# A change to a kernel

A Trainium2 kernel in raw Bass. Each change is traced through the code before it is run; then its result is given, and at the end why.

## The inputs

The reference program's inputs, by name, type and shape:

~~~text
x: float32 [128, 128, 256]
ctx_1024: float32 [128, 128, 256]
L0_attn_W_qkv: float32 [256, 768]
L0_attn_b_qkv: float32 [768]
L0_attn_W_proj: float32 [256, 256]
L0_attn_b_proj: float32 [256]
L0_xattn_Wi_w: float32 [8, 768]
L0_xattn_Wi_b: float32 [8]
L0_xattn_Wf_w: float32 [8, 768]
L0_xattn_Wf_b: float32 [8]
L0_xattn_gn_w: float32 [256]
L0_xattn_gn_b: float32 [256]
L0_ffn_W1: float32 [1024, 256]
L0_ffn_b1: float32 [1024]
L0_ffn_W2: float32 [256, 1024]
L0_ffn_b2: float32 [256]
L0_ffn_scale: float32 []
~~~

## The kernel

This version passes the check below. Parts that the changes do not touch are left out, as marked.

~~~python
from contextlib import ExitStack
import math
import numpy as np
import concourse.bass as bass
from concourse import mybir
F32 = mybir.dt.float32
BF16 = mybir.dt.bfloat16
F32R = mybir.dt.float32r
ACT = mybir.ActivationFunctionType
ALU = mybir.AluOpType
AX_X = mybir.AxisListType.X
P = 128
D = 256
S = 128
G = 4
N = G * S
KD = D // P
DV = D + 4
HID = 1024
H = S // 2
KH = HID // P
# ... lines 22 to 27 left out
SCALE = (D // 16) ** -0.5
# ... lines 29 to 31 left out
ORDER = (0, 2, 4, 6, 1, 3, 5, 7)
# ... lines 33 to 36 left out
class Stage:
# ... lines 38 to 40 left out
    def on(self, it):
        return not isinstance(it, int) or self.first <= it <= self.last
class Counter:
    def __init__(self, handle, stage, per, base):
        self.h, self.stage, self.per, self.base = handle, stage, per, base
    def at(self, it, k):
        if isinstance(it, int) and it < self.stage.first:
            return self.base
        if isinstance(it, int) and it > self.stage.last:
            return self.base + self.stage.steps * self.per
        return it * self.per + (self.base + k - self.stage.first * self.per)
class Chain:
# ... lines 53 to 55 left out
        self.it, self.k = it, 0
    def value(self, k):
        if isinstance(self.it, int):
# ... lines 59 to 70 left out
    def end(self, steps=1):
        assert isinstance(self.it, int) or self.k == self.per, (self.k, self.per)
        self.total += self.k * steps
def build(nc, x, ctx_in, W_qkv, b_qkv, W_proj, b_proj, Wi_w, Wi_b, Wf_w, Wf_b, gn_w, gn_b,
# ... lines 75 to 78 left out
    COMING = Stage(-1, NG - 2)
    SELF = Stage(0, NG - 1)
    CROSS = Stage(1, NG)
    FFN = Stage(2, NG + 1)
    NORMS = Stage(0, NG)
    ctx = ExitStack()
    with ctx:
# ... lines 86 to 90 left out
        def per_step(name, stage, per):
            c = Counter(sem(name), stage, per, 0 if stage is COMING else 1)
            if stage is not COMING:
                opened.append(c)
            return c
        def run(engine, step, chain=None, end=NG - 1):
            for it in range(FIRST_LOOPED):
                step(it)
            with engine.Fori(FIRST_LOOPED, end) as it:
                step(it)
                if chain is not None:
# ... lines 102 to 105 left out
        Awh, Awl = (sb(n, [P, KD, D], F32R) for n in ("Awh", "Awl"))
# ... lines 107 to 115 left out
        b1c = sb("b1c", [P, KH])
# ... lines 117 to 120 left out
        W2f = sb("W2f", [P, KH, D])
# ... lines 122 to 188 left out
        xn1h, xn1l = xn3h, xn3l
        Z = sb("Z", [P, KD, G, 32])
        tok_r = sb("tok_r", [P, S], F32R)
        tok = sb("tok", [P, S], F32R)
        Zo = sb("Zo", [P, KD, 32])
        E = sb("E", [P, 2, P])
        Er = sb("Er", [P, 2, P], F32R)
        Ef = sb("Ef", [P, 2, P], F32R)
        low_t = sb("low_t", [P, 1])
        low_e = sb("low_e", [P, 1])
        T = sb("T", [P, N], F32R)
        Ev = sb("Ev", [P, D])
        gT = sb("gT", [P, N])
        hs_all = sb("hs_all", [P, KH, N])
        ot = sb("ot", [P, G, D])
        stat = sb("stat", [P, 3, G, 6])
        mean, half_gap, ve, lv, rs0, nt, rs = (
            sb(n, [P, 3, G]) for n in ("mean", "half_gap", "ve", "lv", "rs0", "nt", "rs"))
        def bank(name):
            return ctx.enter_context(nc.psum_tensor(name, [P, 512], F32))
        TAB = [bank("TA"), bank("TB")]
        UAB = [bank("UA"), bank("UB")]
        DD = bank("DD")
        QQ = bank("QQ")
# ... lines 213 to 225 stand in the diff
        stage = QKs[:, :, :, :].rearrange("p a b c -> p (a b c)")
        wn = stage[:, 0:1536].rearrange("p (k e) -> p k e", k=KD)
        wT = stage[:, 1536:3072].rearrange("p (w k d) -> p w k d", w=3, k=KD)
        wp = stage[:, 3072:3584].rearrange("p (k o) -> p k o", k=KD)
        bB = stage[:, 3584:4096].rearrange("p (w k n) -> p w k n", w=2, k=KD)
        place = ot[:, 0, :].rearrange("p (t n) -> p t n", t=2)
        bars = ot[:, 1:3, :].rearrange("p a b -> p (a b)")[:, 0:4 * H]
        low = ot[:, 3, 0:P]
        bcol = sb("bcol", [P, 6])
        wgn = Ng[:, 0:2, :].rearrange("p a b -> p (a b)")
        wg3 = xn2T[:, :, :].rearrange("p a b -> p (a b)")[0:16, 0:3 * D]
        bp_b = sc[:, 0:D]
        RAWB = UAB + [PV, GT, DD, QQ] + UAB
        s_load_a = sem("attention_weights_loaded")
        s_load = sem("other_weights_loaded")
        s_gbias = sem("gate_biases_loaded")
        s_ident = sem("ident_made")
        s_zero = sem("zeroed")
        s_idz = sem("ident_step")
        s_set_pe = sem("setup_pe")
        s_set_v = sem("setup_dve")
        s_pre_a = sem("first_log")
        raw_mm = sem("ffn_weights_turned")
        raw_hi = sem("ffn_weights_copied")
        raw_lo = sem("ffn_weights_rest")
# ... lines 251 to 266 left out
        up_mm = per_step("up_mm", FFN, KH)
# ... lines 268 to 285 left out
        sc_ok = per_step("sc_ok", SELF, 1)
        QKs_ok = per_step("QKs_ok", CROSS, 8)
        h_ok = per_step("h_ok", FFN, KH)
# ... lines 289 to 292 left out
        xn1h_ok = per_step("xn1h_ok", COMING, KD)
        xn1l_ok = per_step("xn1l_ok", COMING, KD)
# ... lines 295 to 300 left out
        xf_ok = per_step("xf_ok", FFN, 1)
# ... lines 302 to 322 left out
        x2_ok = per_step("x2_ok", SELF, G)
# ... lines 324 to 326 left out
        ot_ok = per_step("ot_ok", FFN, G)
# ... lines 328 to 346 left out
        def _(sp):
# ... lines 348 to 359 left out
            for c in range(CB):
                load(b1c[64 * (c % 2):64 * (c % 2) + 64, c // 2:KH:2],
# ... lines 362 to 376 left out
            def t_rows(it):
                sp.wait_ge(t_ok.h, t_ok.at(it, 1))
                sp.wait_ge(up_mm.h, up_mm.at(it, 0))
                for b in range(G):
                    sp.dma_start(T[b::8, b * S:(b + 1) * S].bitcast(F32), tok[32 * b:32 * b + 4 * R, :].bitcast(F32))\
# ... lines 382 to 393 left out
            def step(it):
                if SELF.on(it):
                    sp.wait_ge(x2_ok.h, x2_ok.at(it, 0))
# ... lines 397 to 414 left out
                if not isinstance(it, int) or it + 2 < NG:
# ... lines 416 to 418 left out
                if FFN.on(it):
                    sp.wait_ge(ot_ok.h, ot_ok.at(it, G))
# ... lines 421 to 428 left out
        def _(pool):
# ... lines 430 to 488 left out
            pool.memset(T[:, :].bitcast(F32), 0.0)
            pool.memset(gbias[:, :], 0.0).then_inc(s_zero, 1)
            pool.wait_ge(s_set_v, V_BIAS)
            def step(it):
# ... lines 493 to 507 left out
                if CROSS.on(it):
                    pool.wait_ge(y_ok.h, y_ok.at(it, 1))
                    pool.wait_ge(x2_ok.h, x2_ok.at(it, 0))
# ... lines 511 to 523 left out
        def _(act):
            a = a_chain
            def ln_root(which, ready, rooted, it):
                act.wait_ge(ready.h, ready.at(it, 1))
                a.link(act, act.activation(lv[:, which, :], ve[:, which, :], ACT.Ln))
                act.activation(rs0[:, which, :], lv[:, which, :], ACT.Exp, scale=-0.5).then_inc(rooted.h, 1)
            act.preload_act_table_set(EXP_SET)
            act.wait_ge(ve_ok.h, 1)
            act.activation(lv[:, 0, :], ve[:, 0, :], ACT.Ln).then_inc(s_pre_a, 1)
            act.wait_ge(s_pre_a, 1)
            act.activation(rs0[:, 0, :], lv[:, 0, :], ACT.Exp, scale=-0.5).then_inc(rs0_ok.h, 1)
            def evac(it, mm, ok, banks, dst, free):
                for c in range(KD):
                    act.wait_ge(mm.h, mm.at(it, c + 1))
                    if c == 0:
                        for f in free:
                            act.wait_ge(f.h, f.at(it, f.per))
                    act.activation(dst[:, c, :], banks[c][:, :], ACT.Copy).then_inc(ok.h, 1)
            def apply_first(it):
                act.wait_ge(nmr_ok.h, nmr_ok.at(it, 1))
                act.wait_ge(x_loaded.h, x_loaded.at(it, 16))
                act.wait_ge(xn1T_mm.h, xn1T_mm.at(it, 0))
                for b in range(G):
                    ins = act.activation(xn1[:, b, :], xin[:, b, :], ACT.Identity, bias=nmr[:, b:b + 1],
                                         scale=rs[:, 0, b:b + 1])
# ... lines 549 to 554 stand in the diff
            def keep_v(it):
                act.wait_ge(rowterm_ok.h, rowterm_ok.at(it, 1))
                for b in range(G):
                    act.wait_ge(v_mm.h, v_mm.at(it, b + 1))
                    act.activation(V[:, b, :], VB[b][:, 0:DV], ACT.Copy).then_inc(v_ok.h, 1)
            def evac_xn2T(it):
                for c in range(KD):
                    act.wait_ge(xn2T_mm.h, xn2T_mm.at(it, c + 1))
                    if c == 0:
                        act.wait_ge(gate_mm.h, gate_mm.at(it, 0))
                        act.wait_ge(qk_mm.h, qk_mm.at(it, 0))
                    act.activation(xn2T[:, c, :], DB[1 - c][:, :], ACT.Copy).then_inc(xn2T_ok.h, 1)
            def evac_qT(it, m):
                act.wait_ge(qT_mm.h, qT_mm.at(it, m + 1))
                act.wait_ge(score_mm.h, score_mm.at(it, 1))
                act.wait_ge(c_ok.h, c_ok.at(it, 2 * G))
# ... lines 571 to 580 stand in the diff
                    for c in range(KD):
                        act.wait_ge(xn3T_mm.h, xn3T_mm.at(it, c + 1))
                        if c == 0:
                            act.wait_ge(down_mm.h, down_mm.at(it, 0))
                        act.activation(xn3T[:, c, :], (QQ, DD)[c][:, :], ACT.Copy).then_inc(xn3T_ok.h, 1)
                    for c in range(KD):
                        act.activation(xn3h[:, c, :], (QQ, DD)[c][:, :], ACT.Copy).then_inc(xn3h_ok.h, 1)
                if CROSS.on(it):
                    evac_xn2T(it)
                if FFN.on(it):
                    act.wait_ge(x3_ok.h, x3_ok.at(it, 0))
                    act.wait_ge(stored.h, stored.at(it, 0))
                    act.activation(ot[:, :, :], x3[:, :, :], ACT.Copy).then_inc(xf_ok.h, 1)
                if CROSS.on(it):
                    act.wait_ge(gate_ok.h, gate_ok.at(it, 1))
                    a.link(act, act.activation(gabs, gate[:, :], ACT.Abs))
                    a.link(act, act.activation(lsig, gabs, ACT.Exp, scale=-1.0, bias=cut[:, 0:1]))
                    act.activation(gabs, lsig, ACT.Ln, bias=1.0).then_inc(lnsig_ok.h, 1)
                if COMING.on(it):
                    ln_root(0, ve_ok, rs0_ok, it)
                if SELF.on(it):
                    act.wait_ge(score_mm.h, score_mm.at(it, 1))
                    act.wait_ge(rowterm_ok.h, rowterm_ok.at(it, 1))
                    for b in range(G):
                        ins = act.activation(sc[:, b * S:(b + 1) * S], TAB[0][:, b * S:(b + 1) * S], ACT.Identity,
                                             bias=rowterm[:, b:b + 1], scale=SCALE)
                    ins.then_inc(sc_ok.h, 1)
                if isinstance(it, int) and it == 0:
                    for i in range(4):
                        act.wait_ge(raw_mm, i + 1)
                        hi, _ = w1_parts(i)
                        act.activation(hi, w1_turned(i), ACT.Copy).then_inc(raw_hi, 1)
                if FFN.on(it):
                    act.preload_act_table(ACT.Gelu)
                def keep_qk(t):
                    act.wait_ge(qk_mm.h, qk_mm.at(it, t + 1))
                    if t == 0:
                        act.wait_ge(c_ok.h, c_ok.at(it, 0))
                    for r in (3, 1, 0, 2):
                        act.activation(QKs[:, 2 * t:2 * t + 2, r::4, :],
                                       QKB[r][:, :].rearrange("p (b f i) -> p b f i", b=2, f=2), ACT.Copy)\
                            .then_inc(QKs_ok.h, 1)
                for i, hc in enumerate(ORDER):
                    if i == 4 and CROSS.on(it):
                        keep_qk(0)
# ... lines 626 to 632 stand in the diff
                def dexp(b, hf):
                    act.wait_ge(d_mm.h, d_mm.at(it, 2 * b + hf + 1))
                    act.wait_ge(c_ok.h, c_ok.at(it, max(2 * b + hf - 1, 0)))
                    act.activation(dx[hf], DB[hf][:, :], ACT.Exp)\
                        .then_inc(dexp_ok.h, 1)
                def hs(b):
                    act.wait_ge(pv_mm.h, pv_mm.at(it, b + 1))
                    act.wait_ge(ht_mm.h, ht_mm.at(it, max(b - 1, 0)))
                    act.activation(HS[:, b % 2, :], PB[b % 2][:, 0:D], ACT.Copy).then_inc(HS_ok.h, 1)
                def ht(b):
                    act.wait_ge(ht_mm.h, ht_mm.at(it, b + 1))
                    if b >= 2:
                        act.wait_ge(ng_ok.h, ng_ok.at(it, b - 1))
                        act.wait_ge(hred_ok.h, hred_ok.at(it, b - 1))
                    act.activation(HT[:, b % 2, :, :].rearrange("p k n -> p (k n)"), PB[b % 2][:, 0:2 * (P + 4)], ACT.Copy).then_inc(HT_ok.h, 1)
                    act.wait_ge(HT_ok.h, HT_ok.at(it, b + 1))
                    act.wait_ge(hred_ok.h, hred_ok.at(it, b))
                    act.activation(sq[:, :].rearrange("p (k n) -> p k n", k=2), HT[:, b % 2, :, 0:P], ACT.Square).then_inc(sq_ok.h, 1)
                def exps():
                    act.wait_ge(y_ok.h, y_ok.at(it, 1))
                    for b in range(G):
                        ins = act.activation(y[:, b * S:(b + 1) * S], y[:, b * S:(b + 1) * S], ACT.Exp,
                                             bias=nmx[:, b:b + 1], accum_out=psums[:, b:b + 1])
                    ins.then_inc(probs_ok.h, 1)
                def PT_copy():
                    act.wait_ge(PT_mm.h, PT_mm.at(it, 1))
                    act.activation(PT[:, :], TAB[1][:, :], ACT.Copy).then_inc(PT_ok.h, 1)
                cross, own, coming = CROSS.on(it), SELF.on(it), COMING.on(it)
                if cross:
                    act.wait_ge(md_ok.h, md_ok.at(it, 1))
                    act.activation(em[0:32, :], em[0:32, :], ACT.Exp, scale=-1.0, bias=lntau[0:32, :])\
                        .then_inc(em_ok.h, 1)
                    dexp(0, 0)
                    dexp(0, 1)
                if own:
                    exps()
                if cross:
                    dexp(1, 0)
                    hs(0)
                    dexp(1, 1)
                    ht(0)
                if own:
                    PT_copy()
                if cross:
                    dexp(2, 0)
                    hs(1)
# ... lines 679 to 684 stand in the diff
                        act.activation(W2f[:, 2 * i:2 * i + 2, :],
# ... lines 686 to 705 stand in the diff
                    ln_root(slice(1 if own else 2, 3 if cross else 2), norms_ve_ok, norms_rs0_ok, it)
                if coming:
                    evac_qT(it, 1)
                if isinstance(it, int):
                    a.end()
            run(act, step, a)
        @block.vector
        def _(dve):
            v = v_chain
            setup = [0]
            def done(ins):
                setup[0] += 1
                ins.then_inc(s_set_v, 1)
                dve.wait_ge(s_set_v, setup[0])
            def ln_stats(i, X):
                for b in range(G):
                    ins = dve.bn_stats(stat[:, i, b, :], X[:, b, :])
                return ins
            def ln_moments(which, ready, link):
                even, odd = stat[:, which, :, 0:3], stat[:, which, :, 3:6]
                m, gap, e = mean[:, which, :], half_gap[:, which, :], ve[:, which, :]
                dve.tensor_tensor(m, even[..., 1], odd[..., 1], ALU.add)
# ... lines 728 to 754 left out
            def xn1_low(it):
                dve.wait_ge(up_mm.h, up_mm.at(it, KH))
                for c in range(KD):
                    dve.wait_ge(xn1h_ok.h, xn1h_ok.at(it, c + 1))
                    dve.tensor_tensor(xn1l[:, c, :], xn1T[:, c, :], xn1h[:, c, :].bitcast(F32), ALU.subtract)\
                       .then_inc(xn1l_ok.h, 1)
# ... lines 761 to 765 left out
            for w in range(3):
                n += 1
                dve.wait_ge(s_set_pe, n)
                done(dve.tensor_copy(wT[:, w, :, :].rearrange("p k d -> p (k d)"), TAB[w % 2][:, :]))
            for k in range(KD):
                n += 1
                dve.wait_ge(s_set_pe, n)
                done(dve.tensor_copy(Awh[:, k, :], UAB[k][:, 0:D]))
                done(dve.tensor_tensor(Awl[:, k, :], UAB[k][:, 0:D], Awh[:, k, :].bitcast(F32), ALU.subtract))
            for k in range(KD):
                n += 1
                dve.wait_ge(s_set_pe, n)
                done(dve.tensor_copy(Wvh[:, k, 0:D], UAB[k][:, 0:D]))
                done(dve.tensor_tensor(Wvl[:, k, 0:D], UAB[k][:, 0:D], Wvh[:, k, 0:D].bitcast(F32), ALU.subtract))
# ... lines 780 to 782 left out
            done(dve.tensor_scalar(wcol[:, :], QQ[:, KD + 1:2 * KD + 1], SCALE, None, ALU.mult))
# ... lines 784 to 786 left out
            done(dve.tensor_tensor(cvp[:, :], DD[:, D:2 * D], bp_b, ALU.add))
            done(dve.tensor_copy(cq[:, :], QQ[:, 0:KD]))
            done(dve.tensor_scalar(c0[:, :], QQ[:, KD:KD + 1], SCALE, None, ALU.mult))
# ... lines 790 to 796 left out
            done(dve.tensor_copy(WgT[:, :, 0:16], PV[:, 0:64].rearrange("p (k n) -> p k n", k=4)))
# ... lines 798 to 809 left out
            both = GT[:, :].rearrange("p (t c) -> p t c", t=2)
# ... lines 811 to 824 left out
            def step(it):
                coming, own, cross, ffn = COMING.on(it), SELF.on(it), CROSS.on(it), FFN.on(it)
                v.start(it)
                link = lambda ins: v.link(dve, ins)
                if ffn:
# ... lines 830 to 843 left out
                if ffn:
                    dve.wait_ge(gram_mm.h, gram_mm.at(it, 1))
                    dve.wait_ge(t_loaded.h, t_loaded.at(it, 0))
                    link(dve.tensor_copy(tok_r[:, :], GT[:, 0:S]))
                    dve.scalar_tensor_tensor(tok[:, :], tok_r[:, :].bitcast(F32), low_t[:, 0:1], GT[:, 0:S],
# ... lines 849 to 851 left out
                if ffn:
# ... lines 853 to 855 left out
                    dve.scalar_tensor_tensor(Ef[:, :, :], Er[:, :, :].bitcast(F32), low_e[:, 0:1], E[:, :, :],
                                             ALU.mult, ALU.add).then_inc(e_ok.h, 1)
                if coming:
                    dve.wait_ge(x_loaded.h, x_loaded.at(it, 16))
                    stats = ln_stats(0, xin)
                if cross:
                    dve.wait_ge(gate_mm.h, gate_mm.at(it, 1))
                    dve.tensor_scalar(gate[:, :], GT[:, 0:P], gbias[:, 0:1], None, ALU.add).then_inc(gate_ok.h, 1)
                if coming:
# ... lines 865 to 871 left out
                if cross:
                    dve.wait_ge(sel_mm.h, sel_mm.at(it, 1))
                    link(dve.tensor_copy(acs[:, 0:2, :].rearrange("p a n -> p (a n)"), DD[0:32, 0:2 * P]))
                    dve.tensor_tensor_scan(acs[:, 2, :], acs[:, 1, :], DD[0:32, P:2 * P], -3e38,
# ... lines 876 to 896 left out
                if coming:
# ... lines 898 to 901 left out
                if own:
                    dve.wait_ge(sc_ok.h, sc_ok.at(it, 1))
# ... lines 904 to 916 left out
                if isinstance(it, int) and it == 0:
                    for i in range(4):
                        dve.wait_ge(raw_hi, i + 1)
                        hi, lo = w1_parts(i)
                        dve.tensor_tensor(lo, w1_turned(i), hi.bitcast(F32), ALU.subtract).then_inc(raw_lo, 1)
# ... lines 922 to 927 left out
                def o_out(b):
# ... lines 929 to 931 left out
                    dve.tensor_tensor(ot[:, b, :], OB[b][:, 0:D], ot[:, b, :], ALU.add).then_inc(ot_ok.h, 1)
                def gT_copy():
                    dve.wait_ge(gT_mm.h, gT_mm.at(it, 1))
                    dve.wait_ge(adapt_mm.h, adapt_mm.at(it, 0))
                    dve.scalar_tensor_tensor(gT[:, :].rearrange("p (b s) -> p b s", b=G),
                                             GT[:, :].rearrange("p (b s) -> p b s", b=G), bias_row[:, 0:1],
# ... lines 938 to 960 left out
                def add_x2(b):
# ... lines 962 to 965 left out
                    dve.scalar_tensor_tensor(x2[:, b, :], XB[b][:, (b % 2) * D:(b % 2) * D + D],
                                             rinv[:, b:b + 1], xb[:, b, :], ALU.mult, ALU.add).then_inc(x2_ok.h, 1)
# ... lines 968 to 975 left out
                if ffn:
# ... lines 977 to 980 left out
                if cross:
                    dve.wait_ge(em_mm.h, em_mm.at(it, 1))
                    dve.tensor_copy(emT[:, :], GT[:, 0:32]).then_inc(emT_ok.h, 1)
# ... lines 984 to 986 left out
                if ffn:
# ... lines 988 to 996 left out
                if own:
                    for b in range(G):
                        add_x2(b)
                    dve.wait_ge(x2_ok.h, x2_ok.at(it, G))
# ... lines 1001 to 1010 left out
                if ffn:
# ... lines 1012 to 1022 left out
                if coming:
# ... lines 1024 to 1037 left out
                    ln_scale(norms, link)
                if cross:
                    dve.wait_ge(xn3T_mm.h, xn3T_mm.at(it, 2))
                    dve.wait_ge(e_loaded.h, e_loaded.at(it, 0))
                    dve.wait_ge(ev_loaded.h, ev_loaded.at(it, R * G * 16))
                    ln_apply(2, x3, xn3)
                if own:
                    dve.wait_ge(xn2T_mm.h, xn2T_mm.at(it, 2))
                    ln_apply(1, x2, xn2)
                if ffn:
                    o_out(2)
                    o_out(3)
                if isinstance(it, int):
                    v.end()
            run(dve, step, v)
        @block.tensor
        def _(pe):
            def transposes(it, src, banks, mm, waits, chunks=range(KD)):
                for w, k in waits:
                    pe.wait_ge(w.h, w.at(it, k))
                for c in chunks:
                    for b in range(G):
# ... lines 1060 to 1069 stand in the diff
                for b in range(G):
                    for w in (Wvh, Wvl):
# ... lines 1072 to 1092 stand in the diff
            for w in range(3):
                if w == 2:
                    pe.wait_ge(s_set_v, V_WT)
                for ec in range(KD):
                    for kd in range(KD):
                        ins = pe.transpose(TAB[w % 2][:, ec * D + kd * P:ec * D + kd * P + P],
                                           wn[:, kd, w * D + ec * P:w * D + ec * P + P], ident[:, :])
                ins.then_inc(s_set_pe, 1)
            pe.wait_ge(s_set_v, V_WT + 2)
            for k in range(KD):
                for ec in range(KD):
                    ins = pe.matmul(UAB[k][:, 0:D], wT[:, 0, ec, k * P:(k + 1) * P], wT[:, 1, ec, :],
                                    start=(ec == 0), stop=(ec == 1))
                ins.then_inc(s_set_pe, 1)
            turn_xn1(-1, TAB)
            for k in range(KD):
                pe.wait_ge(s_set_v, V_WT + 4 + 2 * k)
                for ec in range(KD):
                    ins = pe.matmul(UAB[k][:, 0:D], wT[:, 2, ec, k * P:(k + 1) * P], wp[:, ec, :],
                                    start=(ec == 0), stop=(ec == 1))
                ins.then_inc(s_set_pe, 1)
            for m in range(KD):
                for ec in range(KD):
                    pe.matmul(QQ[:, KD + 1 + m:KD + 2 + m], wT[:, 0, ec, m * P:(m + 1) * P],
                              bcol[:, 2 + ec:3 + ec], start=(ec == 0), stop=(ec == 1))
            for ec in range(KD):
                pe.matmul(DD[:, D:2 * D], bB[:, 1, ec, :], wp[:, ec, :], start=(ec == 0), stop=(ec == 1))
            for m in range(KD):
                for ec in range(KD):
                    pe.matmul(QQ[:, m:m + 1], wT[:, 1, ec, m * P:(m + 1) * P], bcol[:, ec:ec + 1],
                              start=(ec == 0), stop=(ec == 1))
            for ec in range(KD):
                ins = pe.matmul(QQ[:, KD:KD + 1], bB[:, 0, ec, :], bcol[:, ec:ec + 1], start=(ec == 0), stop=(ec == 1))
            ins.then_inc(s_set_pe, 1)
            for k in range(4):
                src = wg3[0:16, k * P:(k + 1) * P] if k < 2 else wgn[0:16, (k - 2) * P:(k - 1) * P]
                ins = pe.transpose(PV[:, 16 * k:16 * k + 16], src, ident[0:16, 0:16])
            ins.then_inc(s_set_pe, 1)
            pe.wait_ge(s_zero, 1)
            for t in range(2):
# ... lines 1133 to 1141 stand in the diff
                for i in range(4):
                    for q in range(4):
                        for c in range(2):
                            ins = pe.matmul(RAWB[i][U * c:U * c + U, q * P:(q + 1) * P],
                                            w1n[i % 2][:, q, 2 * (i // 2) + c::CB], ident[:, :],
                                            start=True, stop=True)
                    ins.then_inc(raw_mm, 1)
# ... lines 1149 to 1154 stand in the diff
                            ins = pe.matmul(RAWB[4 + i][U * c:U * c + U, kk * D + oc * P:kk * D + oc * P + P],
                                            w2n[oc][:, i * D + 2 * kk + c:(i + 1) * D:CB], ident[:, :],
                                            start=True, stop=True)
                ins.then_inc(raw_mm, 1)
            def step(it):
                coming, own, cross, ffn = COMING.on(it), SELF.on(it), CROSS.on(it), FFN.on(it)
                pe.wait_ge(emT_ok.h, emT_ok.at(it, 0))
                pe.wait_ge(gT_ok.h, gT_ok.at(it, 0))
                pe.wait_ge(ctxT_ok.h, ctxT_ok.at(it, 0))
                pe.wait_ge(qT_ok.h, qT_ok.at(it, 0))
                def gates():
                    pe.wait_ge(xn2T_ok.h, xn2T_ok.at(it, 2))
                    pe.wait_ge(t_ok.h, t_ok.at(it, 1))
                    for k in range(4):
                        src = xn2T if k < 2 else ctxT
                        for b in range(G):
                            ins = pe.matmul(GT[32 * b:32 * b + 32, 0:S], WgT[:, k, :], src[:, k % 2, b * S:(b + 1) * S],
                                            start=(k == 0), stop=(k == 3))
                    ins.then_inc(gate_mm.h, 1)
                def sums():
                    pe.wait_ge(csum_ok.h, csum_ok.at(it, 1))
                    pe.matmul(DD[0:32, P:2 * P], sel_i[:, :], csum[:, :], start=True, stop=True)
                    pe.matmul(DD[0:32, 0:P], sel_f[:, :], csum[:, :], start=True, stop=True).then_inc(sel_mm.h, 1)
                def score(b):
                    for k in range(KD):
                        ins = pe.matmul(TAB[0][:, b * S:(b + 1) * S], qT[:, k, b * S:(b + 1) * S],
                                        xn1T[:, k, b * S:(b + 1) * S], start=(k == 0), stop=(k == 1))
                    return ins
                if ffn:
                    transposes(it, xn3, [QQ, DD], xn3T_mm, [(xn_ok[2], 0), (dexp_ok, 0)])
                if own:
                    for b in range(G):
                        ins = score(b)
                    ins.then_inc(score_mm.h, 1)
                if isinstance(it, int) and it == 0:
                    turn_w1()
                    turn_w2(0)
                    turn_w2(1)
                if ffn:
                    pe.wait_ge(z_ok.h, z_ok.at(it, 1))
                    pe.wait_ge(ot_ok.h, ot_ok.at(it, 0))
                    for k in range(KD):
                        for b in range(G):
                            ins = pe.matmul(GT[32 * b:32 * b + 32, 0:S], Z[:, k, b, :],
                                            xn3T[:, k, b * S:(b + 1) * S], start=(k == 0), stop=(k == 1))
                    ins.then_inc(gram_mm.h, 1)
                def up(i):
                    hc = ORDER[i]
                    if i == 0:
                        pe.wait_ge(ot_ok.h, ot_ok.at(it, 0))
# ... lines 1205 to 1228 stand in the diff
                        pe.wait_ge(gate_ok.h, gate_ok.at(it, 1))
                    else:
                        pe.wait_ge(QKs_ok.h, QKs_ok.at(it, 4))
                    for b in range(2):
                        tok = slice((2 * t + b) * S, (2 * t + b + 1) * S)
                        for f in range(2):
                            for r in range(4):
                                lane = slice(32 * r, 32 * r + 32)
                                ins = pe.matmul(QKB[r][:, (2 * b + f) * P:(2 * b + f + 1) * P],
                                                ctxT[lane, f, tok], xn2T[lane, f, tok], start=True, stop=True)
                    ins.then_inc(qk_mm.h, 1)
                if cross:
                    turn_xn2(it)
                for i in range(4):
                    if ffn:
                        up(i)
                    if i == 0 and cross:
                        gates()
                if ffn:
                    up_adapter(0)
                if cross:
                    sums()
                for i in range(4, KH):
                    if ffn:
                        up(i)
                    if cross and i in (4, 6):
                        qk(i // 2 - 2)
                if ffn:
                    up_adapter(1)
                def down(b, part=range(KH)):
                    if part[0] == 0 and b == 0:
                        pe.wait_ge(QKs_ok.h, QKs_ok.at(it, 7))
# ... lines 1261 to 1267 stand in the diff
                            pe.wait_ge(h_ok.h, h_ok.at(it, i + 1))
                        elif b == 1 and i == 0:
                            pe.wait_ge(h_ok.h, h_ok.at(it, 5))
                        ins = pe.matmul(OB[b][:, 0:D], hs_all[:, k, b * S:(b + 1) * S], W2f[:, k, :],
                                        start=(i == 0), stop=(i == KH - 1))
                    if part[-1] == KH - 1:
                        ins.then_inc(down_mm.h, 1)
                def low_rank():
                    pe.wait_ge(zo_ok.h, zo_ok.at(it, 1))
                    pe.wait_ge(QKs_ok.h, QKs_ok.at(it, 8))
                    pe.wait_ge(h_ok.h, h_ok.at(it, KH))
                    for k in range(KD):
                        for c in range(CB):
                            ins = pe.matmul(GT[32 * c:32 * c + 32, :], Zo[:, k, :], hs_all[:, KD * c + k, :],
                                            start=(k == 0), stop=(k == 1))
                    ins.then_inc(gT_mm.h, 1)
                def adapt(b):
                    if b == 0:
                        pe.wait_ge(gT_ok.h, gT_ok.at(it, 1))
                        pe.wait_ge(ev_loaded.h, ev_loaded.at(it, R * G * 16))
                    pe.matmul(OB[b][:, 0:D], gT[:, b * S:(b + 1) * S], Ev[:, :], start=False, stop=True,
                              skip_group_check=True).then_inc(adapt_mm.h, 1)
# ... lines 1290 to 1300 left out
                def pv(b):
# ... lines 1302 to 1305 left out
                    elif b == 1:
                        pe.wait_ge(h_ok.h, h_ok.at(it, 6))
# ... lines 1308 to 1311 left out
                                        C[:, b % 2, h, :], start=True, stop=True)
                    ins.then_inc(pv_mm.h, 1)
                def turn_h(b):
                    pe.wait_ge(HS_ok.h, HS_ok.at(it, b + 1))
                    for k in range(2):
                        ins = pe.matmul(PB[b % 2][:, k * (P + 4):(k + 1) * (P + 4)], HS[:, b % 2, k * P:(k + 1) * P],
                                        centre[:, :], start=True, stop=True)
                    ins.then_inc(ht_mm.h, 1)
                def turn_em():
                    pe.wait_ge(em_ok.h, em_ok.at(it, 1))
                    pe.wait_ge(QKs_ok.h, QKs_ok.at(it, 8))
                    pe.wait_ge(gT_ok.h, gT_ok.at(it, 1))
                    pe.transpose(GT[:, 0:P], em[:, :], ident[:, :]).then_inc(em_mm.h, 1)
                def turn_probs():
                    pe.wait_ge(probs_ok.h, probs_ok.at(it, 1))
                    for b in range(G):
                        ins = pe.transpose(TAB[1][:, b * S:(b + 1) * S], y[:, b * S:(b + 1) * S], ident[:, :])
                    ins.then_inc(PT_mm.h, 1)
                def attend(b):
                    if b == 0:
                        pe.wait_ge(PT_ok.h, PT_ok.at(it, 1))
# ... lines 1333 to 1338 stand in the diff
                        ins.then_inc(px_mm.h, 1)
                if cross:
                    decay(0, 0)
                    decay(0, 1)
                if ffn:
                    down(0)
                    low_rank()
                if cross:
                    decay(1, 0)
                    pv(0)
                    decay(1, 1)
                    turn_em()
                if own:
                    turn_probs()
                if cross:
                    turn_h(0)
                    decay(2, 0)
                if ffn:
                    adapt(0)
                if cross:
                    pv(1)
                    decay(2, 1)
                if own:
                    attend(0)
                    attend(1)
                if cross:
                    turn_h(1)
                    decay(3, 0)
                if ffn:
                    down(1, range(0, 4))
                if cross:
                    pv(2)
                    decay(3, 1)
                if own:
                    attend(2)
                    attend(3)
                if cross:
                    turn_h(2)
                if ffn:
                    down(1, range(4, KH))
# ... lines 1379 to 1384 stand in the diff
                    pe.wait_ge(raw_hi, 8)
                    pe.wait_ge(raw_lo, 4)
# ... lines 1387 to 1401 stand in the diff
            run(pe, step)
LOADS_A = 6
LOADS = 2 * KD + CB + 3
V_WT = 7 + 2 + 1
V_BIAS = V_WT + 2 + 4 + 4 + 6
SETUP_V = V_BIAS + 2 + 1 + 2 + 1 + 8 + 1 + 3 + 5 + 2
def kernel(**inputs):
    import concourse.bacc as bacc
    from concourse.bass_utils import run_bass_kernel_spmd
    nc = bacc.Bacc("TRN2", target_bir_lowering=False, num_devices=1)
    names = ["x", "ctx_1024", "L0_attn_W_qkv", "L0_attn_b_qkv", "L0_attn_W_proj", "L0_attn_b_proj",
             "L0_xattn_Wi_w", "L0_xattn_Wi_b", "L0_xattn_Wf_w", "L0_xattn_Wf_b", "L0_xattn_gn_w",
             "L0_xattn_gn_b", "L0_ffn_W1", "L0_ffn_b1", "L0_ffn_W2", "L0_ffn_b2", "L0_ffn_scale"]
    arrays, args = {}, []
    for name in names:
        a = np.ascontiguousarray(inputs[name])
        if a.ndim == 0:
            a = a.reshape(1)
        arrays[name] = a
        args.append(nc.dram_tensor(name, a.shape, mybir.dt.from_np(a.dtype), kind="ExternalInput").ap())
    out = nc.dram_tensor("out", arrays["x"].shape, F32, kind="ExternalOutput").ap()
# ... lines 1423 to 1425 left out
~~~

## The check

Each version is built for the chip and then run in the instruction-level simulator with its race detector on. The run must end, and the outputs must be finite and agree with the reference within bounds. A version can fail by a data race, a semaphore race, a deadlock, NaN or inf, wrong values, a read of memory that it has not written, or a refusal by the build. The simulator fills memory that was never written with NaN and refuses most reads of bytes that still belong to an earlier tile. The race detector takes semaphore waits and drains, with what follows from them, as order. Queue order serves between TensorE's matmuls and transposes, except in the row-tile case below; on another engine it does not order a compute instruction's write after an earlier compute instruction's read, whatever the distance. It also counts as data races, when nothing orders them, two engines on one PSUM bank and 32-partition quadrant, reads included; two matmuls from different row tiles of one tiling mode into one bank and quadrant; and two Pool instructions in which different Q7 cores both read or both write the same 16 partitions, the cores being counted from each operand's start partition. A wait on an engine's compute instruction covers its earlier compute instructions. Most reads of SBUF or PSUM bytes last written under another tensor's name are refused, padding included.

## Change 1, to the kernel above

~~~diff
--- before.py
+++ after.py
@@ -213,13 +213,13 @@
         PV = bank("PV")
         GT = bank("GT")
         gabs, lsig = GT[:, P:2 * P], GT[:, 2 * P:3 * P]
-        UP = UAB + [PV, TAB[1]]
-        QKB = [TAB[0], QQ, GT, DD]
+        UP = UAB + [PV, TAB[1], TAB[0], UAB[1], PV, TAB[1]]
+        QKB = [UAB[0], QQ, GT, DD]
         DB = [DD, QQ]
         PB = [PV, UAB[1]]
-        OB = [TAB[0], UAB[0], GT, UAB[0]]
+        OB = [UAB[0], TAB[0], GT, UAB[0]]
         VB = [QQ, DD, UAB[1], PV]
-        XB = [TAB[1], TAB[1], TAB[0], TAB[0]]
+        XB = [TAB[1], TAB[1], UAB[0], UAB[0]]
         raw = hs_all[:, :, :].rearrange("p a b -> p (a b)")
         w1n = [raw[:, 1024 * i:1024 * i + 1024].rearrange("p (q d) -> p q d", q=4) for i in range(2)]
         w2n = [raw[:, 2048 + 1024 * i:3072 + 1024 * i] for i in range(2)]
@@ -549,6 +549,7 @@
                 ins.then_inc(xn_ok[0].h, 1)
             def evac_xn1T(it, banks):
                 evac(it, xn1T_mm, xn1T_ok, banks, xn1T, [score_mm])
+            def evac_xn1h(it, banks):
                 act.wait_ge(up_mm.h, up_mm.at(it, KH))
                 for c in range(KD):
                     act.activation(xn1h[:, c, :], banks[c][:, :], ACT.Copy).then_inc(xn1h_ok.h, 1)
@@ -571,10 +572,11 @@
                 act.activation(qT[:, m, :], TAB[m][:, :], ACT.Identity, bias=cq[:, m:m + 1]).then_inc(qT_ok.h, 1)
             apply_first(-1)
             evac_xn1T(-1, TAB)
+            evac_xn1h(-1, TAB)
             act.wait_ge(s_set_v, V_BIAS)
+            keep_v(-1)
             evac_qT(-1, 0)
             evac_qT(-1, 1)
-            keep_v(-1)
             def step(it):
                 a.start(it)
                 if FFN.on(it):
@@ -626,7 +628,7 @@
                         keep_qk(1)
                     if FFN.on(it):
                         act.wait_ge(up_mm.h, up_mm.at(it, i + 1))
-                        act.activation(hs_all[:, hc, :], UP[i % 4][:, :], ACT.Gelu, bias=b1c[:, hc:hc + 1])\
+                        act.activation(hs_all[:, hc, :], UP[i][:, :], ACT.Gelu, bias=b1c[:, hc:hc + 1])\
                             .then_inc(h_ok.h, 1)
                 if FFN.on(it) and CROSS.on(it):
                     act.preload_act_table_set(EXP_SET)
@@ -679,6 +681,12 @@
                     dexp(2, 1)
                 if cross:
                     ht(1)
+                if cross:
+                    dexp(3, 0)
+                    hs(2)
+                    dexp(3, 1)
+                if coming:
+                    apply_first(it)
                 if isinstance(it, int) and it == 0:
                     for i in range(4):
                         act.wait_ge(raw_mm, 5 + i)
@@ -686,20 +694,17 @@
                                        RAWB[4 + i][:, :].rearrange("p (k o) -> p k o", k=2), ACT.Copy)\
                             .then_inc(raw_hi, 1)
                 if cross:
-                    dexp(3, 0)
-                    hs(2)
-                    dexp(3, 1)
-                if coming:
-                    apply_first(it)
-                if cross:
                     ht(2)
                     hs(3)
                     ht(3)
+                if coming:
+                    evac_xn1T(it, (QQ, DD))
+                if cross:
                     act.wait_ge(harg_ok.h, harg_ok.at(it, 1))
                     a.link(act, act.activation(htmp[:, :], harg[:, :], ACT.Ln))
                     act.activation(hrs0[:, :], htmp[:, :], ACT.Exp, scale=-0.5).then_inc(hrs0_ok.h, 1)
                 if coming:
-                    evac_xn1T(it, (QQ, DD))
+                    evac_xn1h(it, (QQ, DD))
                     keep_v(it)
                     evac_qT(it, 0)
                 if own or cross:
@@ -1060,10 +1065,12 @@
                         ins = pe.transpose(banks[c][:, b * S:(b + 1) * S], src[:, b, c * P:(c + 1) * P], ident[:, :])
                     ins.then_inc(mm.h, 1)
             def turn_xn1(it, banks):
+                if isinstance(it, int) and it == 0:
+                    pe.wait_ge(raw_hi, 6)
                 transposes(it, xn1, banks, xn1T_mm, [(xn_ok[0], 1), (dexp_ok, 2 * G)])
             def turn_xn2(it):
                 transposes(it, xn2, [QQ, DD], xn2T_mm, [(xn_ok[1], 0), (xn3h_ok, 2)])
-            def project_v(it):
+            def project(it):
                 pe.wait_ge(xn1h_ok.h, xn1h_ok.at(it, KD))
                 pe.wait_ge(dexp_ok.h, dexp_ok.at(it, 2 * G))
                 pe.wait_ge(HT_ok.h, HT_ok.at(it, G))
@@ -1072,21 +1079,23 @@
                         for k in range(KD):
                             pe.matmul(VB[b][:, 0:DV], xn1h[:, k, b * S:(b + 1) * S], w[:, k, :],
                                       start=(w is Wvh and k == 0), stop=False)
+                pe.wait_ge(x2_ok.h, x2_ok.at(it, 2))
+                pe.wait_ge(ot_ok.h, ot_ok.at(it, 2))
+                for m in range(KD):
+                    for w in (Awh, Awl):
+                        for k in range(KD):
+                            pe.matmul(TAB[m][:, :], w[:, k, m * P:(m + 1) * P], xn1h[:, k, :],
+                                      start=(w is Awh and k == 0), stop=False)
                 pe.wait_ge(xn1l_ok.h, xn1l_ok.at(it, KD))
                 for b in range(G):
                     for k in range(KD):
                         ins = pe.matmul(VB[b][:, 0:DV], xn1l[:, k, b * S:(b + 1) * S], Wvh[:, k, :],
                                         start=False, stop=(k == 1))
                     ins.then_inc(v_mm.h, 1)
-            def project_q(it):
-                pe.wait_ge(x2_ok.h, x2_ok.at(it, G))
-                pe.wait_ge(xn1h_ok.h, xn1h_ok.at(it, KD))
-                pe.wait_ge(xn1l_ok.h, xn1l_ok.at(it, KD))
                 for m in range(KD):
-                    for w, xt in ((Awh, xn1h), (Awl, xn1h), (Awh, xn1l)):
-                        for k in range(KD):
-                            ins = pe.matmul(TAB[m][:, :], w[:, k, m * P:(m + 1) * P], xt[:, k, :],
-                                            start=(w is Awh and xt is xn1h and k == 0), stop=(xt is xn1l and k == 1))
+                    for k in range(KD):
+                        ins = pe.matmul(TAB[m][:, :], Awh[:, k, m * P:(m + 1) * P], xn1l[:, k, :],
+                                        start=False, stop=(k == 1))
                     ins.then_inc(qT_mm.h, 1)
             pe.wait_ge(s_ident, 1)
             pe.wait_ge(s_load_a, 16 * LOADS_A)
@@ -1133,9 +1142,8 @@
                 ins = pe.matmul(GT[:, 4 * H * t:4 * H * (t + 1)], place[:, t, :], bars[:, :], start=True, stop=True)
             ins.then_inc(s_set_pe, 1)
             pe.wait_ge(s_set_v, V_WT + 6)
-            project_q(-1)
             pe.wait_ge(s_set_v, SETUP_V)
-            project_v(-1)
+            project(-1)
             def turn_w1():
                 pe.wait_ge(s_load, 16 * LOADS)
                 pe.wait_ge(v_ok.h, v_ok.at(-1, G))
@@ -1149,6 +1157,7 @@
             def turn_w2(i):
                 if i >= 2:
                     pe.wait_ge(raw_lo, i - 1)
+                    pe.wait_ge(x2_ok.h, x2_ok.at(0, G))
                 for kk in range(2):
                     for oc in range(KD):
                         for c in range(2):
@@ -1205,24 +1214,26 @@
                         pe.wait_ge(xn3h_ok.h, xn3h_ok.at(it, 2))
                     elif i == 1:
                         pe.wait_ge(HT_ok.h, HT_ok.at(it, 0))
-                    elif i >= 4:
+                    elif i == 4:
+                        pe.wait_ge(sc_ok.h, sc_ok.at(it, 1))
+                    elif i >= 5:
                         pe.wait_ge(h_ok.h, h_ok.at(it, i - 3))
                     for w, xt in ((W1h, xn3h), (W1l, xn3h), (W1h, xn3l)):
                         for k in range(KD):
                             if i == 0 and xt is xn3l:
                                 pe.wait_ge(xn3l_ok.h, xn3l_ok.at(it, k + 1))
-                            pe.matmul(UP[i % 4][:, :], w[:, k, hc * P:(hc + 1) * P], xt[:, k, :],
+                            pe.matmul(UP[i][:, :], w[:, k, hc * P:(hc + 1) * P], xt[:, k, :],
                                       start=(w is W1h and xt is xn3h and k == 0), stop=False)
                 def up_adapter(j):
                     if j == 0:
                         pe.wait_ge(t_loaded.h, t_loaded.at(it, G * 16))
                         pe.wait_ge(e_ok.h, e_ok.at(it, 1))
                     for r in range(R):
-                        pe.matmul(UP[r][:, :], Ef[32 * r:32 * r + 32, j, :], T[32 * r:32 * r + 32, :],
+                        pe.matmul(UP[4 * j + r][:, :], Ef[32 * r:32 * r + 32, j, :], T[32 * r:32 * r + 32, :],
                                   start=False, stop=True).then_inc(up_mm.h, 1)
                 def qk(t):
                     if t == 0:
-                        pe.wait_ge(sc_ok.h, sc_ok.at(it, 1))
+                        pe.wait_ge(h_ok.h, h_ok.at(it, 1))
                         pe.wait_ge(xn3h_ok.h, xn3h_ok.at(it, 2))
                         pe.wait_ge(t_ok.h, t_ok.at(it, 1))
                         pe.wait_ge(acs_ok.h, acs_ok.at(it, 1))
@@ -1261,7 +1272,7 @@
                     elif part[0] == 0 and b == 2:
                         pe.wait_ge(emT_ok.h, emT_ok.at(it, 1))
                     elif part[0] == 0 and b == 3:
-                        pe.wait_ge(ot_ok.h, ot_ok.at(it, 2))
+                        pe.wait_ge(x2_ok.h, x2_ok.at(it, G))
                     for i in part:
                         k = ORDER[i]
                         if b == 0 and i >= 4:
@@ -1333,6 +1344,8 @@
                         pe.wait_ge(v_ok.h, v_ok.at(it, 0))
                     elif b == 2:
                         pe.wait_ge(ot_ok.h, ot_ok.at(it, 1))
+                        if isinstance(it, int) and it == 0:
+                            pe.wait_ge(raw_lo, 1)
                     ins = pe.matmul(XB[b][:, (b % 2) * D:(b % 2) * D + D], PT[:, b * S:(b + 1) * S], V[:, b, 0:D],
                                     start=True, stop=True)
                     if b % 2 == 1:
@@ -1379,6 +1392,8 @@
                     adapt(1)
                 if cross:
                     pv(3)
+                if coming:
+                    turn_xn1(it, (QQ, DD))
                 if isinstance(it, int) and it == 0:
                     turn_w2(2)
                     turn_w2(3)
@@ -1387,15 +1402,10 @@
                 if cross:
                     turn_h(3)
                 if ffn:
-                    down(2, range(0, 4))
-                if coming:
-                    turn_xn1(it, (QQ, DD))
-                if ffn:
-                    down(2, range(4, KH))
+                    down(2)
                     adapt(2)
                 if coming:
-                    project_v(it)
-                    project_q(it)
+                    project(it)
                 if ffn:
                     down(3)
                     adapt(3)
~~~

### Trace

1. Hunks in order.
 - Banks: `UP` gets eight entries (UA, UB, PV, TB, TA, UB, PV, TB); `QKB[0]` TA→UA; `OB` becomes UA, TA, GT, UA; `XB[2:4]` TA→UA.
 - ACT: `evac_xn1T` is split into xn1T and `evac_xn1h`; the prologue keeps V before qT; Gelu reads `UP[i]`.
 - ACT: `dexp(3,*)`, `hs(2)` and `apply_first` move ahead of the it=0 W2 copies; `evac_xn1T` moves ahead of the `harg` block.
 - PE: `turn_xn1` waits `raw_hi` 6 at it=0; `project` merges V and Q, with waits `x2_ok` 2 and `ot_ok` 2. The prologue calls it once, after SETUP_V.
 - PE: `turn_w2(2..3)` waits `x2_ok`; `up(4)` waits `sc_ok`; `up_adapter` uses `UP[4*j+r]`; `qk(0)` waits `h_ok` 1; `down(3)` waits `x2_ok` G; `attend(2)` at it=0 waits `raw_lo` 1; `turn_xn1` moves to after `pv(3)`; `down(2)` is undivided.

2. UA through a middle step. `up(0)` waits `ot_ok.at(it, 0)`, so the earlier `o_out(3)` read of UA is over. Is the earlier `add_x2(2..3)` read over too? `turn_xn2` precedes `up(0)` and waits `xn_ok[1]`. The DVE applies xn2 after `dve.wait_ge(x2_ok.h, x2_ok.at(it, G))`, so it is.
 Next, `up_adapter(0)` ends the group, Gelu 0 raises `h_ok` to 1, and `qk(0)` waits for that. `keep_qk` copies in order 3,1,0,2, so the seventh `QKs_ok` covers r=0 of t=1, which is UA. `down(0)` waits 7. `attend(2)` waits `ot_ok` 1, after `o_out(0)`. `down(3)` waits `x2_ok` G. Each UA reuse is ordered.

3. TA. Score is read by ACT; `ins.then_inc(sc_ok.h, 1)` follows the four reads, and `up(4)` waits for it. Gelu 4 is hs chunk i=4, giving `h_ok` 5; `down(1, range(0, 4))` waits `h_ok` 5 before starting OB[1]=TA. `o_out(1)` raises `ot_ok` to 2, which `project` awaits before starting TAB[0]. For TB, `x2_ok` 2 covers XB[0] and XB[1], both TB. Closed.

4. Does `up(4)` losing its `h_ok` 1 wait expose hs_all in `down(0)`? For i<4, `down(0)` has no `h_ok` wait, but `up(7)` waits `h_ok` 7−3=4, so chunks 0..3 are written. At it=NG+1, where `qk` is absent, the same wait also covers the Gelu 0 read of UA.
 `up(5..7)` wait `h_ok` 2, 3, 4, matching UB, PV, TB, which held i=1, 2, 3.

5. Accumulation flags. `first_mm` clears a whole bank in the quadrants written, by the Trainium skill's PSUM page, so open groups that each use `first_mm` must not share a bank and quadrant. OB[0] in UA is open from `down(0)` to `adapt(0)`: in between come DD, QQ, PV, GT and TB writes only, with attends later. OB[1] in TA is open across `attend(2..3)`, now UA, so nothing strikes it. In `project`, the six open groups sit in QQ, DD, UB, PV, TA, TB, each distinct, each started once. The row tiles of `up_adapter(1)` go to TA, UB, PV, TB, and those of `qk` to UA, QQ, GT, DD: one bank per row tile.

6. it=0, with neither cross nor ffn. PE: score, `turn_w1` (`raw_mm` 1..4, into UA, UB, PV, GT), `turn_w2(0)` into DD, `turn_w2(1)` into QQ (5, 6), probs, attends. `attend(2)` writes UA after `raw_lo` 1, which itself follows `raw_hi` 1; both readers of UA are done.
 `turn_xn1` then waits `raw_hi` 6 and `xn_ok[0]`. On ACT, `apply_first` stands before the copies, and copies 5 and 6 need `raw_mm` 5 and 6, already issued. So `raw_hi` reaches 6. Copies 7 and 8 need `turn_w2(2)` and `(3)`, which follow `turn_xn1`; PE gets there. `turn_w2(2)` waits `x2_ok` G, from the DVE after four attends. ACT finishes the copies, then `evac_xn1T`. PE's `raw_hi` 8 wait follows. No cycle, and DD/QQ are not overwritten early.

7. Prologue. `project(-1)` waits `x2_ok.at(-1,2)` and `ot_ok.at(-1,2)`, both the base of 1, the same kind of value as the `dexp_ok` and `HT_ok` waits that stood in `project_v(-1)`. `xn1h_ok.at(-1,2)` = −2+0+2+2 = 2, so ACT has finished reading TAB. SETUP_V covers the setup readers of QQ, DD, PV and UAB. ACT runs `keep_v(-1)` and then `evac_qT`; PE raises `v_mm` before `qT_mm`, the same order. `turn_w1` waits `v_ok.at(-1, G)` before overwriting UB and PV. Whether some unseen DVE setup step needs qT first is in left-out lines; nothing printed says so.

8. Middle step, possible cycle around the earlier `turn_xn1`. PE: `turn_h(2)`, `adapt(1)`, `pv(3)`, `turn_xn1`, `turn_h(3)`. `turn_xn1` needs `dexp_ok` 8 and `apply_first`; ACT issues these after `ht(1)`, needing `d_mm` 8, `pv_mm` 3 and `ht_mm` 1, all earlier on PE. `ht(2)` needs `turn_h(2)`, earlier. `hs(3)` needs `pv(3)`, earlier; `turn_h(3)` needs `hs(3)`, and ACT reaches it without `xn1T_mm`. `evac_xn1T` follows `ht(3)`. No cycle.

9. `project` now needs `ot_ok` 2 before V ends. Could the DVE hold `o_out(1)` behind the norms, which depend on `project`? The calls of `o_out(0)` and `o_out(1)` are left out; the printed ffn blocks before `if coming:` are where room exists, and only `o_out(2)` and `o_out(3)` are printed after `ln_scale`. The norm chain does pass through `evac_qT(it, 0)`, so the position matters, but no printed line puts `o_out(1)` late.

10. SBUF. xn1T is written after `score_mm` in full, and its DVE reader `xn1_low` waits `xn1h_ok`, a later ACT instruction. The xn1h overwrite of xn3h keeps its `up_mm` KH wait. QQ and DD are read twice by ACT before `project` starts there, guarded by `xn1h_ok` KD. The dropped `x2_ok` G wait in project at it=1 (no `down(3)`) leaves UA to the next `up(0)`, closed in step 2 through `xn_ok[1]`.

11. Weighing. No fault was met in the printed lines. The riskiest new access is `qk(0)` overwriting UA behind Gelu 0 and `down(0)` after it; `h_ok.at(it, 1)` and `QKs_ok.at(it, 7)` close both. The remaining doubt is a deadlock through the unseen place of `o_out(1)`. The forecast is a pass.

Verdict before the run: it passes the check (chance of passing: 82 in 100).

### Result

The version failed with a data race.

~~~text
PsumBankConflict: PSUM bank conflict (core 0): PE WRITE(UA) and the earlier DVE READ(UA) both use PSUM bank 2, partitions 0-31, and nothing orders them: the earlier instruction is DVE instruction #3866 and engine PE is only synchronized with DVE instructions through #3865.
Prior Instruction I-2757 : DVE TensorTensor wait:S[xf_ok]>=33 out=[dt.float32@ot_set:[[1024, 128], [1, 256]]] in=[dt.float32@UA_set:[[512, 128], [1, 256]], dt.float32@ot_set:[[1024, 128], [1, 256]]] op=AluOpType.add  update:S[ot_ok]++1
Current Instruction I-4445 :  PE Matmult wait:S[x2_ok]>=129 out=[dt.float32@UA_set:[[512, 128], [1, 256]]] in=[dt.float32@W2f_set:[[2048, 128], [1, 256]], dt.float32@hs_all_set+384:[[4096, 128], [1, 128]]] start_tensor_calc=True stop_tensor_calc=False tile_size=(128, 128) tile_position=(0, 0) 
~~~

## Trying a fix

The DVE add is `o_out(0)`: it reads UA, writes `ot` at offset 0 and waits `xf_ok` 33. `hs_all_set+384` is 3*S, so the PE write opens `down(3)`. `x2_ok` 129 is 1 + 32*4, its final value (`NG` is thus 32), and `xf_ok.at(it, 1)` equals `it`, so this is step 33, `NG + 1`. `SELF` ended at 31: no `add_x2` or `attend(2)` runs, and the wait is already met. The change replaced `ot_ok` 2 with `x2_ok` G in `down(3)`; step 2 of the trace checked only a middle step. `down(3)` needs both this step's `ot_ok` 1, for OB[0] in UA, and `x2_ok` G, for XB in UA. OB[1] is TA, so 2 is unnecessary. The other changed waits keep their cover past their stages' ends.

~~~diff
--- before.py
+++ after.py
@@ -1273,4 +1273,5 @@
                         pe.wait_ge(emT_ok.h, emT_ok.at(it, 1))
                     elif part[0] == 0 and b == 3:
+                        pe.wait_ge(ot_ok.h, ot_ok.at(it, 1))
                         pe.wait_ge(x2_ok.h, x2_ok.at(it, G))
                     for i in part:
~~~

`ot_ok` 1 is raised by the very add that reads UA, so `down(3)` follows it in steps 32 and 33 as well. The version before the change waited for `ot_ok` 2 at this place, and `adapt(0)` stands earlier on PE, so a new deadlock is unlikely. No counter total changes. What remains is a second race in the last steps or a fault resting on left-out DVE lines. Chance of passing: 88 in 100.

The patched version passed the check.

The run confirms that `ot_ok` 1 in `down(3)` closes the race and that no second fault shows in the simulator; the patched version was not run on a chip. It cures the fault and takes back no part of the change. In middle steps `attend(2)` already waits for that count, so no order is added there. The forecast's view of deadlock rests partly on left-out DVE lines.

## Why change 1 failed

What decides the case is that two engines on one PSUM bank and quadrant need order between them, which the check and the Trainium skill's PSUM page both state. Before the change, `pe.wait_ge(ot_ok.h, ot_ok.at(it, 2))` gave it in every FFN step. By that page the hardware neither arbitrates nor stalls, so on a chip accesses that do collide raise an error and can give wrong data; whether the timing collides there was not run.

The trace in hindsight. Step 2 went wrong: "`down(3)` waits `x2_ok` G. Each UA reuse is ordered." It ran a middle step only, where `attend(2)` holds `ot_ok` 1 ahead of `down(3)`, and assumed the same for the drain steps.

The printed code shows otherwise. `SELF = Stage(0, NG - 1)` and `FFN = Stage(2, NG + 1)` differ, and `at` returns `self.base + self.stage.steps * self.per` past the last step, so `x2_ok.at(NG, G)` and `x2_ok.at(NG + 1, G)` ask for nothing new. The removed line was never listed with what it had ordered; step 1 recorded only the new wait.

Step 4 did visit NG + 1, but only for the hs_all chunks and the Gelu 0 read of UA. Step 10 looked at a missing wait in an early step and not at the last ones. Step 11 named `qk(0)` as the riskiest access and left its doubt on a deadlock, while the unordered pair was `down(3)` after `o_out(0)`.

To carry over. When a wait is replaced by one on a counter of another pipeline stage, evaluate the new value in the steps where that stage is already off, since a counter clamped past its stage's end asks only for that stage's final count, which says nothing of the current step, and waits inside its `if` blocks are gone.
